# A change to a kernel

A Trainium2 kernel in raw Bass. Each change is traced through the code before it is run; then its result is given, and at the end why.

## The inputs

From the reference program:

~~~python
kernel_name = 'mk_adaln_d1_jaxref_r4_69b49a'
~~~

The reference program's inputs, by name, type and shape:

~~~text
L0_attn_out: float32 [4, 2048, 256]
L0_attn_Ww: float32 [256, 256]
L0_attn_Wr: float32 [256, 256]
L0_attn_decay: float32 [4]
L0_attn_log_alpha: float32 [4]
L0_ffn_w1_w: float32 [1024, 256]
L0_ffn_w1_s: float32 [1024]
L0_ffn_w2_w: float32 [1024, 256]
L0_ffn_w2_s: float32 [1024]
L0_ffn_h1_w: float32 [1024, 1024]
L0_ffn_h1_s: float32 [1024]
L0_ffn_h2_w: float32 [1024, 1024]
L0_ffn_h2_s: float32 [1024]
L0_ffn_w3_w: float32 [256, 1024]
L0_ffn_w3_s: float32 [256]
L0_c: float32 [4, 256]
L0_wmod: float32 [256, 1536]
~~~

## The kernel

This version passes the check below. Parts that the changes do not touch are left out, as marked.

~~~python
from contextlib import ExitStack
import numpy as np
import concourse.bass as bass
from concourse import mybir
F32 = mybir.dt.float32
F32R = mybir.dt.float32r
I32 = mybir.dt.int32
U16 = mybir.dt.uint16
ACT = mybir.ActivationFunctionType
ALU = mybir.AluOpType
AX = mybir.AxisListType
P = 128
B, T, D = 4, 2048, 256
H, DH, C = 4, 64, 64
HID = 1024
KT = D // P
HK = HID // P
NB = B // 2
NP = NB * (H // 2)
STEPS = T // C
TOK = NB * P
HB = C // 2
SB = 8
FS = SB - 1
MASKS = 3
PASS = 12
EPS = 1e-5
# ... lines 28 to 31 left out
BLOCKS = BLK_W3 + HK * KT
SLOT = 8
SLOTS = BLOCKS // SLOT
UNIT_SLOTS = 2
CO_E, CO_DIST, CO_ID = 0, 1, 2
CO_FIRST = CO_ID + P
CO_EYE = CO_FIRST
CO_SUB = CO_EYE + SB
CO_MASK = CO_SUB + HB // SB
CO_BLK = CO_MASK + MASKS * C
CO_UP = CO_BLK + 2
CO_TURN = CO_UP + C
CO_ROW = CO_TURN + P
CO_UNIT = CO_ROW + P
CO_N = CO_UNIT + HB
CHECKS = {0: (0,), 1: (1,), 2: (2, 3, 4, 5), 3: (6,), 4: (7,), 5: (8, 9, 10)}
WARM_START, WARM_CHAIN, WARM_FLAG, WARM_JUMP = 3, 4, 2, 3
ROUNDS_ACT = {2: (4, 5)} | {3 + k: (6 + k,) for k in range(11)}
ROUNDS_POOL = {0: (0, 2), 1: (1, 3)} | {5 + k: (17 + k,) for k in range(5)}
def constants():
    c = np.zeros((P, CO_N), np.float32)
    p = np.arange(P)[:, None]
    j, i = p % C, np.arange(C)[None, :]
    c[:, CO_ID:CO_ID + P] = np.eye(P)
    c[:, CO_EYE:CO_EYE + SB] = j % SB == np.arange(SB)[None, :]
    c[:, CO_SUB:CO_SUB + HB // SB] = j % HB // SB == np.arange(HB // SB)[None, :]
    c[:, CO_MASK:CO_MASK + C] = (j // SB == i // SB) & (j > i)
    c[:, CO_MASK + C:CO_MASK + 2 * C] = (j // HB == i // HB) & (j // SB < i // SB)
    c[:, CO_MASK + 2 * C:CO_MASK + 3 * C] = (j >= HB) & (i < HB)
    c[:, CO_BLK:CO_BLK + 2] = j // HB == np.arange(2)[None, :]
    c[:, CO_UP:CO_UP + C] = i > j
    c[:, CO_DIST] = np.abs(p[:, 0] - (C - 1))
    c[:, CO_TURN:CO_TURN + P] = (p // C == p.T // C) & (j + j.T == C - 1)
    c[C - 1, CO_ROW:CO_ROW + P] = 1.0
    c[:, CO_UNIT:CO_UNIT + HB] = j % HB == np.arange(HB)[None, :]
    c[:, CO_E] = np.e
    return c
def half(k):
    return slice(C * k, C * k + C)
def adaln_block(nc, x, wts, wv, wr, wmod, cT, scales, s3, decay, const, out):
    with ExitStack() as ctx:
        def sb(name, shape, dt=F32, c=ctx):
            return c.enter_context(nc.sbuf_tensor(name, [P] + list(shape), dt))
        def sem(name):
            return ctx.enter_context(nc.semaphore(name))
        def sems(name, n):
            return [sem(f"{name}{i}") for i in range(n)]
        main(nc, ctx, sb, sem, sems, x, wts, wv, wr, wmod, cT, scales, s3, decay, const, out)
def main(nc, ctx, sb, sem, sems, x, wts, wv, wr, wmod, cT, scales, s3, decay, const, out):
    pow_dram = nc.dram_tensor("decay_powers", (H, P), F32, kind="Internal").ap()
    duo = [ctx.enter_context(nc.psum_tensor(f"duo{i}", [P, 2, 512], F32)) for i in range(2)]
    solo = [ctx.enter_context(nc.psum_tensor(f"solo{i}", [P, 512], F32)) for i in range(2)]
    mlp = [ctx.enter_context(nc.psum_tensor(f"mlp{i}", [P, 512], F32)) for i in range(2)]
# ... lines 85 to 102 left out
    state = sb("state", [NP, 2, DH])
# ... lines 104 to 109 left out
    NPAIR = H // 2
    DEC_PAIR, DEC_ALL, DEC_ALPHA = slice(0, NPAIR), slice(NPAIR, NPAIR + H), slice(NPAIR + H, NPAIR + H + NPAIR)
    with ExitStack() as early:
        wmod_sb = sb("wmod_sb", [KT, 6 * D], F32, early)
# ... lines 114 to 132 left out
    wmod_in, hi_in = sems("wmod_in", 2), sems("hi_in", SLOTS // UNIT_SLOTS)
    exp_ready, gamma_ready, pow_ready = sem("exp_ready"), sem("gamma_ready"), sem("pow_ready")
    pow_turned, pow_row, pow_out, pow_in, pow_full = sem("pow_turned"), sem("pow_row"), sem("pow_out"), sem("pow_in"), sem("pow_full")
# ... lines 136 to 156 left out
    gram = sb("gram", [2, NP, C])
    intra = [sb(f"intra{i}", [2, NP, C]) for i in range(2)]
    rg = sb("rg", [NP, 2, C])
    near, cross, far = (sb(k, [2, NP, C]) for k in ("near", "cross", "far"))
# ... lines 161 to 174 left out
    x1 = [sb(f"x1_{i}", [NB, D]) for i in range(2)]
    st2 = sb("st2", [NB, 6])
    mv2 = sb("mv2", [NB, 2])
    ve2 = sb("ve2", [NB])
    rstd2 = sb("rstd2", [NB])
    xn2 = sb("xn2", [NB, D])
# ... lines 181 to 199 left out
    inv_ready, inv_t_ready, inv_moved, diag_ready = sem("inv_ready"), sem("inv_t_ready"), sem("inv_moved"), sem("diag_ready")
# ... lines 201 to 207 left out
    o_state_ready, oT_ready, ao_full, ao_scaled, x1_ready = sem("o_state_ready"), sem("oT_ready"), sem("ao_full"), sem("ao_scaled"), sem("x1_ready")
    ln2_stats, ln2_mv, ln2_ve, ln2_rstd, xn2_ready = (sem(k) for k in (
        "ln2_stats", "ln2_mv", "ln2_ve", "ln2_rstd", "xn2_ready"))
# ... lines 211 to 220 left out
    def listed(first, columns, between):
        items = list(first)
        for item in columns:
            items += [item] + between.get(item[:2], [])
        return items
    mixed = listed([("rg", 0, 0), ("start", 0, 1)], late + layers[:2 * HK], {
        ("l3", 0): [("norm2", 0, 0)],
        ("l3", 1): [("values", 0, 1), ("pred", 0, 0), ("gram", 0, 1), ("turn", 0, 0), ("intra", 0, 1), ("u", 0, 0)],
        ("l3", 2): [("fs", 0, 1)],
        ("l3", 3): [("fs", 1, 1)],
        ("l3", 4): [("fs", 2, 1)],
        ("l3", 5): [("ln2", 0, 0), ("fs", 3, 1)],
        ("l3", 6): [("ln2", 1, 0), ("expand", 0, 1)],
        ("l3", 7): [("parts", 0, 0), ("silu", 0, 0), ("y", 0, 0), ("y", 1, 0)],
        ("l1", 7): [("lead", 0, 0), ("far", 0, 1), ("stats", 0, 2)],
        ("l2", 0): [("old", 0, 0), ("norm", 0, 2)],
        ("l2", 1): [("keys", 0, 0)],
        ("l2", 2): [("join", 0, 0), ("square", 0, 2)],
        ("l2", 3): [("length", 0, 2)],
        ("l2", 4): [("n", 3, 1), ("state", 0, 0)],
        ("l2", 5): [("unit", 0, 2)],
        ("l2", 6): [("attn_out", 0, 0), ("residual", 0, 2)],
    })
    alone = [(*item, 0) if len(item) == 2 else item for item in (
        ("check", 0), ("ready", 0), ("start", 0), ("spread", 0), ("tables", 0), ("gram", 0), ("heads", 0), ("check", 1), ("values", 0), ("gates", 0), ("warm", WARM_CHAIN),
        ("intra", 0), ("fs", 0), ("fs", 1), ("fs", 2), ("fs", 3), ("expand", 0), ("far", 0), ("stats", 0, 1), ("check", 2), ("n", 1),
        ("n", 2), ("n", 3), ("norm", 0, 1), ("heads", 1), ("round", 0), ("square", 0, 1), ("length", 0, 1), ("check", 3), ("solve", 0), ("unit", 0, 1), ("wr", 0),
        ("keys", 0), ("check", 4), ("solve", 1), ("start", 0, 1), ("round", 1), ("residual", 0), ("state", 0), ("gram", 1, 1), ("rg", 0, 1), ("check", 5),
        ("attn_out", 0), ("values", 0, 1), ("pred", 0, 1), ("warm", WARM_FLAG))]
    opening = [(*item, 0) for item in (
        ("norm2", 0), ("turn", 0), ("flag", 0), ("flag", 1), ("ln2", 0), ("ln2", 1), ("u", 0), ("intra", 0), ("fs", 0), ("parts", 0), ("residual", 0),
        ("round", 2), ("silu", 0))]
    second = listed([], layers[:2 * HK], {
        ("l1", 0): [("fs", 1, 0)],
        ("l1", 2): [("fs", 2, 0)],
        ("l1", 4): [("fs", 3, 0), ("expand", 0, 0), ("far", 0, 0)],
        ("l1", 7): [("n", 1, 0), ("stats", 0, 1)],
        ("l2", 0): [("round", 3, 0), ("n", 2, 0), ("norm", 0, 1)],
        ("l2", 1): [("round", 4, 0), ("n", 3, 0), ("keys", 0, 0), ("square", 0, 1)],
        ("l2", 2): [("round", 5, 0)],
        ("l2", 3): [("round", 6, 0), ("solve", 0, 0), ("length", 0, 1)],
        ("l2", 4): [("round", 7, 0), ("old", 0, 0), ("solve", 1, 0), ("unit", 0, 1)],
        ("l2", 5): [("round", 8, 0), ("state", 0, 0)],
        ("l2", 6): [("round", 9, 0), ("attn_out", 0, 0), ("start", 0, 1), ("rg", 0, 1)],
        ("l2", 7): [("round", 10, 0), ("values", 0, 1), ("gram", 0, 1), ("intra", 0, 1), ("residual", 0, 1)],
    })
    third = listed([], late + layers[:2 * HK], {
        ("l3", 0): [("round", 11, 0), ("norm2", 0, 0), ("fs", 0, 0)],
        ("l3", 1): [("round", 12, 0), ("pred", 0, 0), ("turn", 0, 0), ("u", 0, 0), ("fs", 1, 0)],
        ("l3", 2): [("round", 13, 0), ("fs", 2, 0), ("stats", 0, 1)],
        ("l3", 3): [("fs", 3, 0)],
        ("l3", 4): [("ln2", 0, 0), ("expand", 0, 0), ("norm", 0, 1)],
        ("l3", 5): [("ln2", 1, 0)],
        ("l3", 6): [("n", 1, 0), ("far", 0, 0), ("residual", 0, 1), ("square", 0, 1)],
        ("l3", 7): [("parts", 0, 0), ("silu", 0, 0), ("length", 0, 1), ("n", 2, 0), ("y", 0, 0), ("unit", 0, 1), ("y", 1, 0), ("n", 3, 0)],
        ("l1", 0): [("start", 0, 1)],
        ("l1", 2): [("gram", 0, 1), ("intra", 0, 1)],
        ("l1", 4): [("fs", 0, 1)],
        ("l1", 5): [("fs", 1, 1)],
        ("l1", 6): [("fs", 2, 1)],
        ("l1", 7): [("solve", 0, 0), ("fs", 3, 1)],
        ("l2", 0): [("old", 0, 0), ("values", 0, 1), ("expand", 0, 1), ("keys", 0, 0)],
        ("l2", 1): [("solve", 1, 0), ("stats", 0, 2)],
        ("l2", 2): [("state", 0, 0), ("far", 0, 1)],
        ("l2", 3): [("n", 1, 1), ("norm", 0, 2)],
        ("l2", 4): [("square", 0, 2)],
        ("l2", 5): [("n", 2, 1), ("length", 0, 2)],
        ("l2", 6): [("unit", 0, 2)],
        ("l2", 7): [("n", 3, 1), ("attn_out", 0, 0), ("residual", 0, 2)],
    })
    def low_halves(words):
        return words.bitcast(U16).rearrange("p (n two) -> p two n", two=2)[:, 0, :]
    def walk(part, n, g, items):
        for name, k, ahead in items:
            a = n + ahead
            if isinstance(n, int):
                if (name, k, ahead) in late or name == "y":
                    happens = 2 <= n <= STEPS + 1
                elif name in ("l1", "l2", "norm2", "turn", "ln2", "parts", "silu"):
                    happens = 1 <= n <= STEPS
                else:
                    happens = a < STEPS
                if not happens:
                    continue
            part(name, k, a, (g + ahead) % 2)
    def of_step(name, k, n):
        return n - 1 if name == "l3" else n
    def begun(n, items):
        if items is mixed:
            return min(n + 2, STEPS) if isinstance(n, int) else n + 2
        return 3 if items is third else n + 1
    def first_step(step):
        step(0, 0, alone)
        step(1, 1, opening)
    def run(eng, step):
        step(1, 1, second)
        step(2, 0, third)
        passes = (STEPS - 5) // PASS
        with nc.Fori(0, passes, engines=(eng.engine,), hint_back_edge=True) as i:
            for j in range(PASS):
                step(PASS * i + 3 + j, (3 + j) % 2, mixed)
        for n in range(3 + PASS * passes, STEPS + 2):
            step(n, n % 2, mixed)
    def after(eng, semaphore, value):
        if not isinstance(value, int) or value > 0:
            eng.wait_ge(semaphore, value)
    def tokens(dram, c, t):
        rows = slice(t * C, (t + 1) * C) if isinstance(t, int) else bass.ds(t * C, C)
        return dram[c::2, rows, :].rearrange("b p d -> p b d")
    def second_one(a):
        return isinstance(a, int) and a == 1
    def x_of(a):
        return y if second_one(a) else xin
    def h_of(a):
        return x1[1] if second_one(a) else h
    def turned_h(a):
        return mlp[0][:] if second_one(a) else duo[0][:, 0, :]
    def turned_r(a):
        return mlp[1][:] if second_one(a) else duo[0][:, 1, :]
    def grams(a, e):
        bank = mlp[e] if second_one(a) else duo[1][:, e, :]
        return bank[:, 0:NP * (C + 1)].rearrange("p (q n) -> p q n", n=C + 1)
    gated = [mlp[0], mlp[1], solo[0]]
    def nth(n, k):
        return HK * n - (HK - 1 - k)
    blocks = [(q, c, e) for q in range(NP) for c, e in ((0, 0), (1, 1), (0, 1), (1, 0))]
    quarters = [(e, q, c, i) for e in range(2) for q in range(NP) for c in range(2) for i in range(2)]
    def quarter(c, i):
        return slice(C * c + HB * i, C * c + HB * i + HB)
    def of_head(ap):
        return ap.rearrange("p (k n) -> p k n", n=HB)
    pair_of = [(b, hp) for b in range(NB) for hp in range(H // 2)]
    UNITS = 3 * HK + 2 * NB
    unit = {key[:2]: u for u, key in enumerate(layers)} | {("y", b): 3 * HK + 2 * b for b in range(NB)}
    def units_done(m, u):
        return UNITS * m - (UNITS - 1 - u)
    def store_last(eng, c):
        for b in range(NB):
            eng.wait_ge(y_last[b], 1)
            eng.dma_start(tokens(out, c, STEPS - 1)[:, b:b + 1, :], y[half(c), b:b + 1, :]).then_inc(y_out, 16)
    with nc.Block() as block:
        @block.sync
        def _(sp):
            def load(parts):
                for dst, blk, count in parts:
                    sp.dma_start(w_full[:, dst:dst + count, :],
                                 wts[blk // SLOT].rearrange("p (b n) -> p b n", n=P)[:, blk % SLOT:blk % SLOT + count, :]).then_inc(w_in, 32 // len(parts))
            def load_layers(m):
                for k in range(HK):
# ... lines 370 to 380 left out
            def load_late(m):
                for k in range(HK):
                    if k == 0:
                        sp.wait_ge(l_full[1], nth(m, HK - 1))
                    else:
                        sp.wait_ge(l_full[2], nth(m, k - 1))
                    load([(0, BLK_H2 + HK * k, HK)])
            def load_last(m):
                for k in range(NB):
                    if k == 0:
                        sp.wait_ge(l_full[2], nth(m, HK - 1))
                    else:
                        sp.wait_ge(y_full[k - 1], m)
                    load([(0, BLK_W3, SLOT)])
                    sp.wait_ge(y_half[k], m)
                    load([(0, BLK_W3 + SLOT, SLOT)])
            def program(general):
                run(sp, lambda *args: step(general, *args))
            def keys(p):
                kg_rows = kg[p][:].rearrange("p (b q) e d -> p b (q e d)", b=NB)
                for c in range(2):
                    sp.dma_start(kg_rows[C * c + 1:C * c + C], r[C * c:C * c + C - 1]).then_inc(keys_in, 16)
                    sp.dma_start(kg_rows[C * c:C * c + 1], last[C * c:C * c + 1]).then_inc(keys_in, 16)
            def last_token(n):
                sp.wait_ge(keys_in, 64 * (n + 1))
                for c in range(2):
                    sp.dma_start(last[C * c:C * c + 1], r[C * c + C - 1:C * c + C]).then_inc(last_in, 16)
            def move_inverse(a):
                sp.wait_ge(inv_t_ready, a + 1)
                for c in range(2):
                    sp.dma_start(first_inv_t[half(1 - c)], square_t[half(c)]).then_inc(inv_moved, 16)
            def load_tokens(t):
                for c in range(2):
                    sp.dma_start(xin[half(c)], tokens(x, c, t)).then_inc(x_in, 16)
            def attention(a, p):
                sp.wait_ge(base_ready, a + 1)
                if not isinstance(a, int) or a + 1 < STEPS:
                    load_tokens(a + 1)
                sp.wait_ge(r_ready, a + 1)
                keys(p)
                last_token(a)
# ... lines 422 to 442 left out
                    attention(n + 1, 1 - g)
            sp.dma_start(dec[:], decay).then_inc(decay_in, 16)
            sp.dma_start(con[:, 0:CO_FIRST], const[:, 0:CO_FIRST]).then_inc(first_in, 16)
            load_tokens(0)
            sp.dma_start(con[:, CO_FIRST:CO_N], const[:, CO_FIRST:CO_N]).then_inc(const_in, 16)
            sp.wait_ge(wmod_in[1], 16)
            for i in range(SLOTS // UNIT_SLOTS):
                if i >= 2:
                    sp.wait_ge(hi_in[i - 2], 16 * UNIT_SLOTS)
                if i == 2:
                    sp.wait_ge(pow_out, 16)
                for u in range(UNIT_SLOTS * i, UNIT_SLOTS * (i + 1)):
                    sp.dma_start(w_raw[:, SLOT * u:SLOT * (u + 1), :].rearrange("p b n -> p (b n)"), wts[u]).then_inc(hi_in[i], 16)
                if i == 1:
                    for c in range(2):
                        sp.dma_start(y[half(c)], tokens(x, c, 1)).then_inc(x_next, 16)
                if i == 4:
                    sp.wait_ge(cleared, 1)
                    sp.wait_ge(r_ready, 1)
                    keys(0)
                if i == 6:
                    last_token(0)
            sp.wait_ge(base_ready, 1)
            load_tokens(2)
            sp.wait_ge(r_ready, 2)
            keys(1)
            last_token(1)
            sp.wait_ge(flag_set, 1)
# ... lines 471 to 477 left out
        def _(pool):
            def rsqrt(dst, src, done):
                pool.tensor_tensor(dst[:], src[:], minus_half[:, 0:src.shape[1]], ALU.pow).then_inc(done, 1)
            def stats(a):
                pool.wait_ge(ln1_ve, a + 1)
                rsqrt(rstd1, ve1, ln1_rstd)
            def length(a):
                pool.wait_ge(ss_floor, a + 1)
                rsqrt(rinv, ssm, rinv_ready)
            def masked(dst, mask, e):
                return pool.tensor_tensor(dst[:, e].rearrange("p (b q) n -> p b (q n)", b=NB),
                                          gram[:, e].rearrange("p (b q) n -> p b (q n)", b=NB),
                                          level_mask[:, mask, e].rearrange("p q n -> p (q n)").unsqueeze(1).to_broadcast([P, NB, P]), ALU.mult)
# ... lines 491 to 560 left out
            pool.wait_ge(pool_done, 3)
            pool.tensor_tensor(gam[:], con[:, CO_E:CO_E + 1].to_broadcast([P, 2 * NPAIR + H]), edec[:], ALU.pow).then_inc(exp_ready, 1)
            pool.memset(minus_half[:], -0.5).then_inc(pool_done, 1)
            pool.wait_ge(gamma_ready, 2)
            pool.tensor_tensor(powers[:], gam[:, DEC_ALL], con[:, CO_DIST:CO_DIST + 1].to_broadcast([P, H]), ALU.pow).then_inc(pow_ready, 1)
            pool.wait_ge(pool_done, 4)
            stats(0)
# ... lines 568 to 573 left out
        def _(act):
            def block_diagonal(a):
                act.wait_ge(rest_full, a + 1)
                after(act, own_full, a)
                after(act, mi_full, a)
                for i in range(2):
                    ins = act.activation(diag[:, :, HB * i:HB * (i + 1)], of_head(duo[1][:, 1, 0:2 * NP * HB]), ACT.Copy, scale=con[:, CO_BLK + i:CO_BLK + i + 1])
                ins.then_inc(diag_ready, 1)
            def new_values(a):
                act.wait_ge(vn_full, a + 1)
                act.copy(vn[:].rearrange("p q e n -> p (q e n)"), solo[1][:]).then_inc(vn_ready, 1)
            def step(n, g, items):
                def part(name, k, a, p):
# ... lines 587 to 598 left out
                    if name == "spread":
                        act.wait_ge(gate_done, 5)
                        act.copy(gate_cols[:].rearrange("p g k b n -> p (g k b) n"),
                                 gate_col[:].rearrange("p g k b -> p (g k b)").unsqueeze(2).to_broadcast([P, 2 * KT * B, C])).then_inc(gates_wide, 1)
                    if name == "gates":
                        for b in range(NB):
# ... lines 605 to 614 left out
                    if name == "gram":
                        act.wait_ge(gram_full, now)
                        after(act, far_ready, a)
                        for e in range(2):
                            act.copy(gram[:, e], grams(a, e)[:, :, 0:C]).then_inc(gram_ready[e], 1)
                    if name == "n" and k == 3:
                        block_diagonal(a)
# ... lines 622 to 642 left out
                    if name == "l1":
# ... lines 644 to 648 left out
                        for j in ([k - 1] if k > 0 else []) + ([k] if k == HK - 1 else []):
                            act.wait_ge(prod_ready, nth(n, j))
                            act.copy(act_hi[0][:, j, :], full[j % 3][:]).then_inc(l1_hi, 1)
                    if name in ("l2", "l3"):
                        layer, m = (1 if name == "l2" else 2), of_step(name, k, n)
                        act.wait_ge(l_full[layer], nth(m, k))
                        if k >= 2:
                            act.wait_ge(l_ready[layer], nth(m, k - 2))
                        else:
                            act.wait_ge(l_ready[layer - 1], nth(m, HK - 2 + k))
                        s = scale_sb[:, layer + 1, k:k + 1]
                        act.activation(full[k % 2][:], mlp[k % 2][:, 0:TOK], ACT.Gelu, scale=s)
                        act.activation(act_hi[layer % 2][:, k, :], mlp[k % 2][:, 0:TOK], ACT.Gelu, scale=s).then_inc(l_act[layer], 1)
                walk(part, n, g, items)
            act.dma_start(cT_sb[:], cT).then_inc(c_in, 16)
            for i, cols in enumerate((slice(0, 2 * D), slice(2 * D, 6 * D))):
                act.dma_start(wmod_sb[:, :, cols], wmod[:, :, cols]).then_inc(wmod_in[i], 16)
            act.wait_ge(c_in, 16)
            act.activation(scB[:].rearrange("p k b n -> p (k b) n"), cT_sb[:].rearrange("p k b -> p (k b)").unsqueeze(2).to_broadcast([P, KT * B, C]),
                           ACT.Silu).then_inc(spread_done, 1)
            act.activation(scT[:], cT_sb[:], ACT.Silu).then_inc(spread_done, 1)
            for dst, src in ((s3_sb[:], s3), (scale_sb[:], scales), (wv_sb[:], wv), (wr_turned[half(0)], wr[half(1)]), (wr_turned[half(1)], wr[half(0)])):
                act.dma_start(dst, src).then_inc(small_in, 16)
            act.wait_ge(pow_row, 1)
            act.dma_start(pow_dram, pow_row_sb[0:H, :]).then_inc(pow_out, 16)
            act.wait_ge(mod_full, 2)
            act.copy(sa[:, 1, :], duo[1][:, 1, 0:D])
            act.activation(ca1[:, 1, :], duo[1][:, 1, D:2 * D], ACT.Identity, bias=1.0).then_inc(shift_ready, 1)
            act.wait_ge(pow_out, 16)
            for c in range(2):
                shifted = bass.AP(pow_dram.tensor, pow_dram.offset, [[1, C], [P, H], [1, C]])
                act.dma_start(hank[half(c)], shifted).then_inc(pow_in, 16)
            first_step(step)
            run(act, step)
            store_last(act, 1)
        @block.vector
        def _(dve):
            def norm_stats(src, st, mv, ve, count, stats_done, mv_done, ve_done):
                for b in range(NB):
                    ins = dve.bn_stats(st[:, b, :], src[:, b, :])
                ins.then_inc(stats_done, 1)
                dve.wait_ge(const_in, 16)
                dve.wait_ge(stats_done, count)
                for b in range(NB):
                    ins = dve.bn_aggr(mv[:, b, :], st[:, b, :])
                ins.then_inc(mv_done, 1)
                dve.wait_ge(mv_done, count)
                dve.tensor_scalar(ve[:], mv[:, :, 1], EPS, None, ALU.add).then_inc(ve_done, 1)
            def norm(name, nxt):
                a = nxt - 1
                if name == "stats":
                    if second_one(a):
                        dve.wait_ge(x_next, 32)
                    else:
                        dve.wait_ge(x_in, 32 * nxt - 32 if not isinstance(a, int) or a > 1 else 32)
                    norm_stats(x_of(a), st1, mv1, ve1, nxt, ln1_stats, ln1_mv, ln1_ve)
                if name == "norm":
                    dve.wait_ge(ln1_rstd, nxt)
                    if not second_one(a):
                        after(dve, base_ready, nxt - 1)
                    h_a, x_a = h_of(a), x_of(a)
                    for b in range(NB):
                        ins = dve.scalar_tensor_tensor(h_a[:, b, :], x_a[:, b, :], mv1[:, b, 0:1], ca1[:, b, :], ALU.subtract, ALU.mult)
                    ins.then_inc(h_mid, 1)
                    dve.wait_ge(h_mid, nxt)
                    for b in range(NB):
                        ins = dve.scalar_tensor_tensor(h_a[:, b, :], h_a[:, b, :], rstd1[:, b:b + 1], sa[:, b, :], ALU.mult, ALU.add)
                    ins.then_inc(h_ready, 1)
                if name == "square":
                    dve.wait_ge(h_ready, nxt)
                    after(dve, last_in, 32 * (nxt - 1))
                    dve.tensor_tensor(r[:], h_of(a)[:], h_of(a)[:], ALU.mult).then_inc(sq_ready, 1)
                    dve.wait_ge(sq_ready, nxt)
                    dve.tensor_reduce(ss[:], r[:].rearrange("p b (h d) -> p (b h) d", h=H), AX.X, ALU.add).then_inc(ss_ready, 1)
                    dve.wait_ge(ss_ready, nxt)
                    dve.tensor_scalar(ssm[:], ss[:], 1e-24, None, ALU.max).then_inc(ss_floor, 1)
                if name == "unit":
                    dve.wait_ge(rinv_ready, nxt)
                    dve.tensor_tensor(r[:].rearrange("p b (h d) -> p (b h) d", h=H), h_of(a)[:].rearrange("p b (h d) -> p (b h) d", h=H),
                                      rinv[:].unsqueeze(2).to_broadcast([P, NB * H, DH]), ALU.mult).then_inc(r_ready, 1)
            def first_part(a):
                dve.wait_ge(first_full, a + 1)
                dve.transpose(square_t[:].rearrange("p k n -> p (k n)"), duo[1][:, 0, 0:2 * NP * HB]).then_inc(square_turned, 1)
                dve.tensor_tensor(first_two[:], first_inv_t, of_head(duo[1][:, 0, 2 * NP * HB:4 * NP * HB]), ALU.subtract).then_inc(first_ready, 1)
                dve.wait_ge(const_in, 16)
                dve.wait_ge(square_turned, a + 1)
                dve.tensor_tensor(square_t[:], square_t[:], con[:, CO_UNIT:CO_UNIT + HB].unsqueeze(1).to_broadcast([P, 2 * NP, HB]),
                                  ALU.add).then_inc(square_ready, 1)
            def step_part(a):
                dve.wait_ge(step_full, a + 1)
                dve.tensor_copy(step_nt[:].rearrange("p k n -> p (k n)"), duo[0][:, 0, 0:2 * NP * HB])
                dve.transpose(step_n.rearrange("p k n -> p (k n)"), duo[0][:, 0, 0:2 * NP * HB]).then_inc(step_ready, 1)
            def step(n, g, items):
                def low_part(layer, k):
                    dve.tensor_tensor(act_lo[layer % 2][:, k, :], full[k % 2][:], act_hi[layer % 2][:, k, :].bitcast(F32),
                                      ALU.subtract).then_inc(l_ready[layer], 1)
                def part(name, k, a, p):
# ... lines 746 to 765 left out
                    if name == "keys":
                        dve.wait_ge(keys_in, 64 * now)
                        by_head = kg[p][:].rearrange("p (b q) e d -> p b (q e) d", b=NB)
                        dve.tensor_tensor(by_head, by_head,
                                          tail_decay[:].unsqueeze(1).unsqueeze(3).to_broadcast([P, NB, H, DH]), ALU.mult).then_inc(kg_ready, 1)
                    if name == "intra":
                        if items is alone:
# ... lines 773 to 790 left out
                    if name == "fs" and k > 0:
                        for j in (2 * k - 1, 2 * k):
# ... lines 793 to 795 left out
                            dve.wait_ge(term_ready[j - 1], 2 * now - 1)
                            dve.tensor_tensor(sub_term[:], sub_row[:], low[:, :, j:j + 1].to_broadcast([P, 2 * NP, SB]), ALU.mult).then_inc(term_ready[j - 1], 1)
                            dve.wait_ge(term_ready[j - 1], 2 * now)
                            dve.tensor_tensor(sub[:], sub[:], sub_term[:], ALU.subtract).then_inc(sub_ready[j], 1)
# ... lines 800 to 815 left out
                    if name == "state":
# ... lines 817 to 824 left out
                        else:
# ... lines 826 to 828 left out
                            dve.tensor_tensor(s, s, change, ALU.add).then_inc(state_ready, 1)
                    if name == "attn_out":
                        xo = x1[g]
                        dve.wait_ge(base_ready, now)
                        dve.wait_ge(ao_full, now)
                        dve.tensor_tensor(xo[:], duo[1][:, 0, :].rearrange("p (b n) -> p b n", b=NB),
                                          ga, ALU.mult).then_inc(ao_scaled, 1)
                        dve.wait_ge(ao_scaled, now)
                        dve.tensor_tensor(xo[:], xo[:], base[p][:], ALU.add).then_inc(x1_ready, 1)
                        dve.wait_ge(x1_ready, now)
                        norm_stats(xo, st2, mv2, ve2, now, ln2_stats, ln2_mv, ln2_ve)
                    if name == "norm2":
                        dve.wait_ge(ln2_rstd, n)
                        for b in range(NB):
                            ins = dve.scalar_tensor_tensor(xn2[:, b, :], x1[1 - g][:, b, :], mv2[:, b, 0:1], rstd2[:, b:b + 1].to_broadcast([P, D]),
                                                           ALU.subtract, ALU.mult)
                        ins.then_inc(xn2_ready, 1)
                    if name == "parts":
                        dve.wait_ge(h2_ready, KT * n)
                        flat = h2[:].rearrange("p k b n -> p k (b n)")
                        dve.tensor_copy(xh[:], flat).then_inc(xh_ready, 1)
                        dve.wait_ge(xh_ready, n)
                        dve.tensor_tensor(xl[:], flat, xh[:].bitcast(F32), ALU.subtract).then_inc(xl_ready, 1)
                    if name == "l1":
                        dve.wait_ge(l_act[0], nth(n, k))
                        if k >= 3:
                            dve.wait_ge(l_ready[0], nth(n, k - 3))
                        up, s = gated[k % 3][:, TOK:2 * TOK], scale_sb[:, 1, k:k + 1]
                        dve.scalar_tensor_tensor(full[k % 3][:], up, s, gate[k % 2][:], ALU.mult, ALU.mult).then_inc(prod_ready, 1)
                    if name in ("l2", "l3"):
                        layer, m = (1 if name == "l2" else 2), of_step(name, k, n)
                        dve.wait_ge(l_act[layer], nth(m, k))
# ... lines 861 to 874 left out
            def tables():
# ... lines 876 to 886 left out
                ins.then_inc(tables_ready, 1)
            def heads():
                dve.wait_ge(pow_full, 2)
                for e in range(2):
                    for c in range(2):
                        row_pow = solo[1][half(e), e * NPAIR * C:(e + 1) * NPAIR * C].rearrange("p (q n) -> p q n", n=C)
                        ins = dve.tensor_copy(head_decay[half(e), :, c, :], row_pow)
                ins.then_inc(heads_ready, 1)
            def flag(k):
                if k == 0:
                    dve.wait_ge(checked, SLOTS // UNIT_SLOTS)
                    dve.tensor_reduce(any_low[:], slot_low[:], AX.X, ALU.max).then_inc(flag_col, 1)
                if k == 1:
                    dve.wait_ge(flag_row, 1)
                    dve.tensor_reduce(row_low[0:1, :], duo[1][0:1, 1, 0:P], AX.X, ALU.max).then_inc(flag_col, 1)
                    dve.wait_ge(flag_col, 2)
                    dve.tensor_scalar(flag_i[0:1, :], row_low[0:1, :], 0.0, None, ALU.is_gt).then_inc(flag_set, 1)
            def columns():
                dve.wait_ge(col_full, 1)
                for k in range(KT):
                    dve.tensor_copy(sbm[:, k, :], mlp[0][:, B * k:B * k + B])
                    ins = dve.tensor_scalar(cb1[:, k, :], mlp[0][:, B * (KT + k):B * (KT + k + 1)], 1.0, None, ALU.add)
                ins.then_inc(cols_ready, 1)
            def gates():
# ... lines 911 to 919 left out
                dve.wait_ge(gate_done, 3)
                dve.tensor_tensor(g, size, sign, ALU.mult).then_inc(gate_done, 1)
                dve.wait_ge(gate_done, 4)
                dve.wait_ge(small_in, 5 * 16)
                dve.tensor_tensor(gate_col[:, 1], gate_col[:, 1], s3_sb[:].unsqueeze(2).to_broadcast([P, KT, B]), ALU.mult).then_inc(gate_done, 1)
            dve.wait_ge(exp_ready, 1)
            dve.tensor_scalar(gam[:, 0:NPAIR + H], gam[:, 0:NPAIR + H], 1.0, None, ALU.add).then_inc(gamma_ready, 1)
            dve.wait_ge(gamma_ready, 1)
            dve.reciprocal(gam[:, 0:NPAIR + H], gam[:, 0:NPAIR + H]).then_inc(gamma_ready, 1)
            norm("stats", 1)
            dve.wait_ge(pow_turned, 1)
            dve.tensor_copy(pow_row_sb[0:H, :], solo[1][0:H, 0:P]).then_inc(pow_row, 1)
            dve.wait_ge(mod_full, 1)
            dve.tensor_copy(sa[:, 0, :], duo[1][:, 0, 0:D])
            dve.tensor_scalar(ca1[:, 0, :], duo[1][:, 0, D:2 * D], 1.0, None, ALU.add).then_inc(shift_ready, 1)
            dve.wait_ge(shift_ready, 2)
            norm("norm", 1)
            norm("square", 1)
            columns()
            gates()
            dve.wait_ge(cleared, 1)
            norm("unit", 1)
            first_step(step)
            run(dve, step)
        @block.tensor
        def _(pe):
            def program(general):
                run(pe, lambda *args: step(general, *args))
            def first_term(m, c, to):
                return pe.matmul(of_head(duo[0][half(to), 0, 0:2 * NP * HB])[:, m, :], cross[half(c), m // NP, m % NP, :], inv[half(c), m, :], start=True, stop=True)
            def square_and_term(m, rows):
                return pe.matmul(duo[1][rows, 0, :].rearrange("p (t k n) -> p t k n", t=2, n=HB)[:, :, m, :], step_nt[rows, m, :],
                                 step_and_inv[rows, :, m, :], start=True, stop=True)
            def inner(m, c):
                return pe.matmul(of_head(duo[0][half(c), 1, 2 * NP * HB:4 * NP * HB])[:, m, :], far[half(c), m // NP, m % NP, :],
                                 diag[half(c), m, HB:C], start=True, stop=True)
            def own(p, m, c):
                e, (b, hp) = m // NP, pair_of[m % NP]
                hd = 2 * hp + e
                return pe.matmul(solo[1][half(c), m % NP * P + DH * e:m % NP * P + DH * e + DH], diag[half(c), m, :],
                                 v[p][half(c), b, hd * DH:(hd + 1) * DH], start=m == 0, stop=m == 2 * NP - 1)
            def old_state(b, hp, c, e):
                q, col = b * (H // 2) + hp, NP * DH + (2 * hp + c) * C
                return pe.matmul(duo[1][half(1 - e), b, col:col + C], state[half(e), q, c, :], rg[half(e), q, c, :], start=True, stop=True)
            def corner(m, e, q, c):
                return pe.matmul(solo[1][quarter(c, 1), q * P + DH * e:q * P + DH * e + DH], mi[quarter(c, 0), m, :],
                                 vn[quarter(c, 0), q, e, :], start=False, stop=True, skip_group_check=True)
            def warm(count, bank):
                for _ in range(count):
                    pe.matmul(bank, o_state[:, 0, :], o_state[:].rearrange("p q n -> p (q n)"), start=True, stop=True)
            def step(general, n, g, items):
                def weights_in(m, u):
                    pe.wait_ge(w_in, 32 * units_done(m, u))
                def product(dst, w, parts, is_first, is_last):
                    for i, part in enumerate(parts):
                        general_ops = (w[1], part.bitcast(F32)) if general else (w[0], part)
                        mm = pe.matmul(dst, *general_ops, start=is_first and i == 0, stop=is_last and i == 1)
                    return mm
# ... lines 978 to 1049 left out
                def part(name, k, a, p):
# ... lines 1051 to 1060 left out
                        last_layer(1, False, range(HK // 2, HK))
                    if name == "gates":
                        pe.wait_ge(cols_ready, 1)
                        pe.wait_ge(gates_wide, 1)
                        for b in range(NB):
                            for i in range(2 * KT):
                                mm = pe.transpose(mlp[b][:, i * P:(i + 1) * P], gate_cols[:, i // KT, i % KT, 2 * b:2 * b + 2, :].rearrange("p b n -> p (b n)"), ident)
                            mm.then_inc(gates_spread, 1)
                    if name == "warm":
                        warm(k, duo[0][:, 0, :] if k == WARM_CHAIN else duo[1][:, 1, :])
                    if name == "flag" and k == 0:
                        pe.wait_ge(flag_col, 1)
                        pe.transpose(duo[1][0:1, 1, 0:P], any_low[:], ident).then_inc(flag_row, 1)
                    if name == "ready":
                        pe.wait_ge(small_in, 5 * 16)
                    if name == "tables":
                        pe.wait_ge(pow_in, 32)
                        pe.wait_ge(const_in, 16)
                        flat = hank[:].rearrange("p h n -> p (h n)")
                        pe.matmul(solo[0][:, 0:H * C], con[:, CO_TURN:CO_TURN + P], flat, start=True, stop=True).then_inc(pow_full, 1)
                    if name == "heads" and k == 0:
                        flat = hank[:].rearrange("p h n -> p (h n)")
                        pe.matmul(solo[1][:, 0:H * C], con[:, CO_ROW:CO_ROW + P], flat, start=True, stop=True).then_inc(pow_full, 1)
# ... lines 1084 to 1111 left out
                    if name == "gram":
# ... lines 1113 to 1116 left out
                        if items is second:
                            pe.wait_ge(ao_scaled, a)
                        for q, c, e in blocks:
                            mm = pe.matmul(grams(a, e)[half(c), q, :], rT[p][half(e), q, c, 0:C], rT[p][half(e), q, c, :], start=True, stop=True)
                        mm.then_inc(gram_full, 1)
                    if name == "pred":
# ... lines 1123 to 1127 left out
                        for q, c, e in blocks:
                            mm = pe.matmul(duo[0][half(c), e, q * DH:(q + 1) * DH], rT[p][half(e), q, c, 0:C],
                                           state[half(e), q, c, :], start=True, stop=True)
                        mm.then_inc(pred_full, 1)
                    if name == "n":
                        pe.wait_ge(const_in, 16)
                        if k == 1:
                            pe.wait_ge(cross_ready, now)
                            pe.wait_ge(inv_ready, now)
                            if items is third:
                                pe.wait_ge(state_ready, a)
                        if k == 2:
                            pe.wait_ge(step_ready, now)
                            pe.wait_ge(inv_t_ready, now)
                        if k == 3:
                            pe.wait_ge(square_ready, now)
                            pe.wait_ge(first_ready, now)
                        for m in range(2 * NP) if k == 1 else ():
                            for c in range(2):
                                mm = first_term(m, c, c)
                        for e, q, c, i in quarters if k > 1 else ():
                            rows, m = quarter(c, i), e * NP + q
                            if k == 2:
                                mm = square_and_term(m, rows)
# ... lines 1152 to 1242 left out
            def shift(b):
                for k in range(KT):
                    mm = pe.matmul(duo[1][:, b, :], scB[:, k, 2 * b:2 * b + 2, :].rearrange("p b n -> p (b n)"), wmod_sb[:, k, 0:2 * D],
                                   start=k == 0, stop=k == KT - 1)
                mm.then_inc(mod_full, 1)
            pe.wait_ge(warm_set, 1)
            warm(WARM_START, mlp[1][:])
            pe.wait_ge(spread_done, 1)
            pe.wait_ge(wmod_in[0], 16)
            shift(0)
            pe.wait_ge(pow_ready, 1)
            pe.transpose(solo[1][0:H, 0:P], powers[:], ident).then_inc(pow_turned, 1)
            shift(1)
            pe.wait_ge(spread_done, 2)
            pe.wait_ge(wmod_in[1], 16)
            for q, col in enumerate([c * D + k * P for c in (3, 4, 2, 5) for k in range(KT)]):
                for k in range(KT):
# ... lines 1260 to 1269 left out
INPUTS = ("x", "wts", "wv", "wr", "wmod", "cT", "scales", "s3", "decay", "const")
def kernel(**inputs):
# ... lines 1272 to 1274 left out
    def turned(w):
        o, i = w.shape
        return w.reshape(o // P, P, i // P, P).transpose(3, 0, 2, 1).reshape(P, -1, P)
# ... lines 1278 to 1296 left out
    aps = [nc.dram_tensor(f"in_{k}", arrays[k].shape, F32, kind="ExternalInput").ap() for k in INPUTS]
    out = nc.dram_tensor("out_y", (B, T, D), F32, kind="ExternalOutput").ap()
# ... lines 1299 to 1302 left out
~~~

## The check

Each version is built for the chip and then run in the instruction-level simulator with its race detector on. The run must end, and the outputs must be finite and agree with the reference within bounds. A version can fail by a data race, a semaphore race, a deadlock, NaN or inf, wrong values, a read of memory that it has not written, or a refusal by the build. The simulator fills memory that was never written with NaN and refuses most reads of bytes that still belong to an earlier tile.

## Change 1, to the kernel above

~~~diff
--- before.py
+++ after.py
@@ -44,8 +44,8 @@
 CO_ROW = CO_TURN + P
 CO_UNIT = CO_ROW + P
 CO_N = CO_UNIT + HB
-CHECKS = {0: (0,), 1: (1,), 2: (2, 3, 4, 5), 3: (6,), 4: (7,), 5: (8, 9, 10)}
-WARM_START, WARM_CHAIN, WARM_FLAG, WARM_JUMP = 3, 4, 2, 3
+CHECKS = {0: (0,), 1: (1,), 2: (2, 3, 4), 3: (5,), 4: (6,), 5: (7, 8, 9, 10)}
+WARM_START, WARM_CHAIN, WARM_LINK, WARM_FLAG, WARM_JUMP = 3, 4, 1, 2, 3
 ROUNDS_ACT = {2: (4, 5)} | {3 + k: (6 + k,) for k in range(11)}
 ROUNDS_POOL = {0: (0, 2), 1: (1, 3)} | {5 + k: (17 + k,) for k in range(5)}
 def constants():
@@ -244,16 +244,16 @@
     alone = [(*item, 0) if len(item) == 2 else item for item in (
         ("check", 0), ("ready", 0), ("start", 0), ("spread", 0), ("tables", 0), ("gram", 0), ("heads", 0), ("check", 1), ("values", 0), ("gates", 0), ("warm", WARM_CHAIN),
         ("intra", 0), ("fs", 0), ("fs", 1), ("fs", 2), ("fs", 3), ("expand", 0), ("far", 0), ("stats", 0, 1), ("check", 2), ("n", 1),
-        ("n", 2), ("n", 3), ("norm", 0, 1), ("heads", 1), ("round", 0), ("square", 0, 1), ("length", 0, 1), ("check", 3), ("solve", 0), ("unit", 0, 1), ("wr", 0),
-        ("keys", 0), ("check", 4), ("solve", 1), ("start", 0, 1), ("round", 1), ("residual", 0), ("state", 0), ("gram", 1, 1), ("rg", 0, 1), ("check", 5),
-        ("attn_out", 0), ("values", 0, 1), ("pred", 0, 1), ("warm", WARM_FLAG))]
+        ("warm", WARM_LINK), ("n", 2), ("warm", WARM_LINK), ("n", 3), ("heads", 1), ("warm", WARM_LINK), ("norm", 0, 1), ("round", 0), ("square", 0, 1), ("length", 0, 1),
+        ("solve", 0), ("check", 3), ("unit", 0, 1), ("wr", 0), ("keys", 0), ("solve", 1), ("start", 0, 1), ("check", 4), ("round", 1), ("residual", 0), ("state", 0),
+        ("gram", 1, 1), ("rg", 0, 1), ("intra", 0, 1), ("check", 5), ("fs", 0, 1), ("attn_out", 0), ("values", 0, 1), ("pred", 0, 1), ("warm_end", WARM_FLAG))]
     opening = [(*item, 0) for item in (
-        ("norm2", 0), ("turn", 0), ("flag", 0), ("flag", 1), ("ln2", 0), ("ln2", 1), ("u", 0), ("intra", 0), ("fs", 0), ("parts", 0), ("residual", 0),
+        ("norm2", 0), ("turn", 0), ("fs", 1), ("flag", 0), ("u", 0), ("flag", 1), ("ln2", 0), ("ln2", 1), ("parts", 0), ("residual", 0),
         ("round", 2), ("silu", 0))]
     second = listed([], layers[:2 * HK], {
-        ("l1", 0): [("fs", 1, 0)],
-        ("l1", 2): [("fs", 2, 0)],
-        ("l1", 4): [("fs", 3, 0), ("expand", 0, 0), ("far", 0, 0)],
+        ("l1", 0): [("fs", 2, 0)],
+        ("l1", 2): [("fs", 3, 0)],
+        ("l1", 4): [("expand", 0, 0), ("far", 0, 0)],
         ("l1", 7): [("n", 1, 0), ("stats", 0, 1)],
         ("l2", 0): [("round", 3, 0), ("n", 2, 0), ("norm", 0, 1)],
         ("l2", 1): [("round", 4, 0), ("n", 3, 0), ("keys", 0, 0), ("square", 0, 1)],
@@ -262,31 +262,29 @@
         ("l2", 4): [("round", 7, 0), ("old", 0, 0), ("solve", 1, 0), ("unit", 0, 1)],
         ("l2", 5): [("round", 8, 0), ("state", 0, 0)],
         ("l2", 6): [("round", 9, 0), ("attn_out", 0, 0), ("start", 0, 1), ("rg", 0, 1)],
-        ("l2", 7): [("round", 10, 0), ("values", 0, 1), ("gram", 0, 1), ("intra", 0, 1), ("residual", 0, 1)],
+        ("l2", 7): [("round", 10, 0), ("values", 0, 1), ("norm2", 0, 1), ("gram", 0, 1), ("intra", 0, 1), ("residual", 0, 1)],
     })
     third = listed([], late + layers[:2 * HK], {
-        ("l3", 0): [("round", 11, 0), ("norm2", 0, 0), ("fs", 0, 0)],
+        ("l3", 0): [("round", 11, 0), ("fs", 0, 0)],
         ("l3", 1): [("round", 12, 0), ("pred", 0, 0), ("turn", 0, 0), ("u", 0, 0), ("fs", 1, 0)],
         ("l3", 2): [("round", 13, 0), ("fs", 2, 0), ("stats", 0, 1)],
         ("l3", 3): [("fs", 3, 0)],
-        ("l3", 4): [("ln2", 0, 0), ("expand", 0, 0), ("norm", 0, 1)],
-        ("l3", 5): [("ln2", 1, 0)],
+        ("l3", 4): [("ln2", 0, 0), ("expand", 0, 0)],
+        ("l3", 5): [("ln2", 1, 0), ("norm", 0, 1)],
         ("l3", 6): [("n", 1, 0), ("far", 0, 0), ("residual", 0, 1), ("square", 0, 1)],
         ("l3", 7): [("parts", 0, 0), ("silu", 0, 0), ("length", 0, 1), ("n", 2, 0), ("y", 0, 0), ("unit", 0, 1), ("y", 1, 0), ("n", 3, 0)],
         ("l1", 0): [("start", 0, 1)],
         ("l1", 2): [("gram", 0, 1), ("intra", 0, 1)],
-        ("l1", 4): [("fs", 0, 1)],
-        ("l1", 5): [("fs", 1, 1)],
-        ("l1", 6): [("fs", 2, 1)],
-        ("l1", 7): [("solve", 0, 0), ("fs", 3, 1)],
-        ("l2", 0): [("old", 0, 0), ("values", 0, 1), ("expand", 0, 1), ("keys", 0, 0)],
-        ("l2", 1): [("solve", 1, 0), ("stats", 0, 2)],
-        ("l2", 2): [("state", 0, 0), ("far", 0, 1)],
-        ("l2", 3): [("n", 1, 1), ("norm", 0, 2)],
-        ("l2", 4): [("square", 0, 2)],
-        ("l2", 5): [("n", 2, 1), ("length", 0, 2)],
-        ("l2", 6): [("unit", 0, 2)],
-        ("l2", 7): [("n", 3, 1), ("attn_out", 0, 0), ("residual", 0, 2)],
+        ("l1", 5): [("stats", 0, 2)],
+        ("l1", 7): [("solve", 0, 0)],
+        ("l2", 0): [("old", 0, 0), ("values", 0, 1), ("fs", 0, 1), ("keys", 0, 0)],
+        ("l2", 1): [("solve", 1, 0), ("fs", 1, 1)],
+        ("l2", 2): [("state", 0, 0), ("fs", 2, 1)],
+        ("l2", 3): [("fs", 3, 1), ("expand", 0, 1), ("far", 0, 1)],
+        ("l2", 4): [("n", 1, 1), ("attn_out", 0, 0), ("norm", 0, 2)],
+        ("l2", 5): [("square", 0, 2), ("residual", 0, 2)],
+        ("l2", 6): [("n", 2, 1), ("length", 0, 2), ("unit", 0, 2)],
+        ("l2", 7): [("n", 3, 1)],
     })
     def low_halves(words):
         return words.bitcast(U16).rearrange("p (n two) -> p two n", two=2)[:, 0, :]
@@ -449,8 +447,8 @@
             for i in range(SLOTS // UNIT_SLOTS):
                 if i >= 2:
                     sp.wait_ge(hi_in[i - 2], 16 * UNIT_SLOTS)
-                if i == 2:
-                    sp.wait_ge(pow_out, 16)
+                if i == 1:
+                    sp.wait_ge(pow_in, 32)
                 for u in range(UNIT_SLOTS * i, UNIT_SLOTS * (i + 1)):
                     sp.dma_start(w_raw[:, SLOT * u:SLOT * (u + 1), :].rearrange("p b n -> p (b n)"), wts[u]).then_inc(hi_in[i], 16)
                 if i == 1:
@@ -661,12 +659,12 @@
                         act.activation(act_hi[layer % 2][:, k, :], mlp[k % 2][:, 0:TOK], ACT.Gelu, scale=s).then_inc(l_act[layer], 1)
                 walk(part, n, g, items)
             act.dma_start(cT_sb[:], cT).then_inc(c_in, 16)
-            for i, cols in enumerate((slice(0, 2 * D), slice(2 * D, 6 * D))):
-                act.dma_start(wmod_sb[:, :, cols], wmod[:, :, cols]).then_inc(wmod_in[i], 16)
+            act.dma_start(wmod_sb[:, :, 0:2 * D], wmod[:, :, 0:2 * D]).then_inc(wmod_in[0], 16)
             act.wait_ge(c_in, 16)
             act.activation(scB[:].rearrange("p k b n -> p (k b) n"), cT_sb[:].rearrange("p k b -> p (k b)").unsqueeze(2).to_broadcast([P, KT * B, C]),
                            ACT.Silu).then_inc(spread_done, 1)
             act.activation(scT[:], cT_sb[:], ACT.Silu).then_inc(spread_done, 1)
+            act.dma_start(wmod_sb[:, :, 2 * D:6 * D], wmod[:, :, 2 * D:6 * D]).then_inc(wmod_in[1], 16)
             for dst, src in ((s3_sb[:], s3), (scale_sb[:], scales), (wv_sb[:], wv), (wr_turned[half(0)], wr[half(1)]), (wr_turned[half(1)], wr[half(0)])):
                 act.dma_start(dst, src).then_inc(small_in, 16)
             act.wait_ge(pow_row, 1)
@@ -838,9 +836,9 @@
                         dve.wait_ge(x1_ready, now)
                         norm_stats(xo, st2, mv2, ve2, now, ln2_stats, ln2_mv, ln2_ve)
                     if name == "norm2":
-                        dve.wait_ge(ln2_rstd, n)
+                        dve.wait_ge(ln2_rstd, a)
                         for b in range(NB):
-                            ins = dve.scalar_tensor_tensor(xn2[:, b, :], x1[1 - g][:, b, :], mv2[:, b, 0:1], rstd2[:, b:b + 1].to_broadcast([P, D]),
+                            ins = dve.scalar_tensor_tensor(xn2[:, b, :], x1[1 - p][:, b, :], mv2[:, b, 0:1], rstd2[:, b:b + 1].to_broadcast([P, D]),
                                                            ALU.subtract, ALU.mult)
                         ins.then_inc(xn2_ready, 1)
                     if name == "parts":
@@ -926,9 +924,9 @@
             dve.tensor_scalar(gam[:, 0:NPAIR + H], gam[:, 0:NPAIR + H], 1.0, None, ALU.add).then_inc(gamma_ready, 1)
             dve.wait_ge(gamma_ready, 1)
             dve.reciprocal(gam[:, 0:NPAIR + H], gam[:, 0:NPAIR + H]).then_inc(gamma_ready, 1)
-            norm("stats", 1)
             dve.wait_ge(pow_turned, 1)
             dve.tensor_copy(pow_row_sb[0:H, :], solo[1][0:H, 0:P]).then_inc(pow_row, 1)
+            norm("stats", 1)
             dve.wait_ge(mod_full, 1)
             dve.tensor_copy(sa[:, 0, :], duo[1][:, 0, 0:D])
             dve.tensor_scalar(ca1[:, 0, :], duo[1][:, 0, D:2 * D], 1.0, None, ALU.add).then_inc(shift_ready, 1)
@@ -1067,7 +1065,9 @@
                                 mm = pe.transpose(mlp[b][:, i * P:(i + 1) * P], gate_cols[:, i // KT, i % KT, 2 * b:2 * b + 2, :].rearrange("p b n -> p (b n)"), ident)
                             mm.then_inc(gates_spread, 1)
                     if name == "warm":
-                        warm(k, duo[0][:, 0, :] if k == WARM_CHAIN else duo[1][:, 1, :])
+                        warm(k, duo[0][:, 1, :])
+                    if name == "warm_end":
+                        warm(k, duo[1][:, 1, :])
                     if name == "flag" and k == 0:
                         pe.wait_ge(flag_col, 1)
                         pe.transpose(duo[1][0:1, 1, 0:P], any_low[:], ident).then_inc(flag_row, 1)
~~~

### Trace

1. The diff, hunk by hunk.
- `CHECKS` is regrouped, and `WARM_LINK` = 1 is new.
- `alone`: three one-matmul warms are added; `heads 1`, the solves and the checks move; `intra` and `fs 0` of step 1 move in from `opening`. `fs 1` goes into `opening`.
- `second`: `fs 2`, `fs 3` move up, and `("norm2", 0, 1)` is added at l2 7.
- `third`: `norm2` is removed; `norm (0,1)` moves one slot; the step 3 `fs` chain moves to l2 0..3; `n 1` goes to l2 4, `attn_out` from l2 7 to l2 4, `n 2` to l2 6, and `n 3` stays at l2 7.
- Sync queue: `pow_in` >= 32 at i == 1 replaces `pow_out` >= 16 at i == 2.
- Activation queue: the second `wmod` DMA is issued after the two Silu activations.
- Vector: `norm2` uses `a` and `p`; `norm("stats", 1)` goes after the `pow_row` copy.
- Tensor: `warm` writes `duo[0][:, 1, :]`, and the new `warm_end` writes `duo[1][:, 1, :]`.

2. `CHECKS`. Units 0..10 are all covered: 0 | 1 | 2,3,4 | 5 | 6 | 7..10. That is eleven, in the same ascending order as before. `flag(0)` still waits `checked` for SLOTS // UNIT_SLOTS, after check 5. The loads reach unit 10 after `keys(0)` and `last_token(0)`. Those need `r_ready` 1, which comes from `norm("unit", 1)` before `first_step`. No cycle shows.

3. Can the wait on `pow_in` >= 32 close a circle? Activation issues those two DMAs after `pow_row`, `mod_full` 2 and `pow_out` 16. `pow_row` needs `pow_turned`, which needs `pow_ready`, `gamma_ready` and `exp_ready`. `mod_full` 2 needs `wmod_in[0]` and `spread_done`. The loads of step 0's tokens, `dec` and `con` are all issued before the loop. Nothing in the chain needs unit 1 or later, so it ends. It is also a stronger wait than the old one, since the `pow_in` DMAs are issued after `pow_out` completes, and it comes earlier.

4. The `wmod` DMA. Activation waits `c_in`, runs the two Silus, then issues `wmod_in[1]`. Sync and Tensor wait for that semaphore, and nothing before it on Activation needs it. This closes. Moving `norm("stats", 1)` after the `solo[1]` copy changes no count: `ln1_stats`, `ln1_mv` and `ln1_ve` still reach 1, and the pool queue's `stats(0)` comes after `pow_ready`.

5. `norm2` for a = 2. `walk` tests 1 <= n <= STEPS with n = 1, so it happens. In `second`, g = 1, so p = 0, the wait is `ln2_rstd` >= 2, and the source is `x1[1]`. `attn_out` at n = 1, g = 1 writes `xo = x1[1]` at l2 6, before this. The old call, at n = 2 and g = 0, read `x1[1 - 0]`, the same tensor. In `opening`, n = 1 gives p = 1 and `x1[0]`, which `attn_out` at n = 0 wrote. `xn2` is rewritten while Tensor's `turn` of step 1 is far behind: its MLP fed the l1 and l2 items that Vector already waited for through `l_act`. `xn2_ready` stays 1, 2, 3. This is sound.

6. Warms. o_state is [P, NP, P], so the moving operand is 4 * 128 = 512 fp32, which is one bank. In `alone`, `duo[0][:, 1, :]` first holds the turned r of step 0. `gram 0` reads `rT` and comes earlier on Tensor, so that bank should have been evacuated. The links sit after n 1, n 2 and n 3. n 1 writes `duo[0][:, 0]`, n 2 writes `duo[1][:, 0]`, and `block_diagonal` reads `duo[1][:, 1]`. None is `duo[0][:, 1]`. `inner` writes columns 256..511 of `duo[0][:, 1]` from `diag`, so it belongs after n 3; its call site is left out, and the solves follow the last link. Step 1's turns go to `mlp[0]` and `mlp[1]`. `warm_end` writes the bank that the old WARM_FLAG used. No overlap is found.

7. `intra` of step 1 in `alone`. Vector's code has `if items is alone:` and the body is left out. Before, only a = 0 took it, now a = 1 takes it too. If the branch holds one-time work such as `tables()`, it would be repeated on a `solo[0]` that may have changed. Those lines are left out, so this stays open and carries only some doubt.

8. `third`, n = 2, g = 0. The new order on every queue is: l2 3, fs 3 / expand / far (step 3), l2 4, n 1 (step 3), attn_out (step 2), norm, l2 5, square, l2 6, n 2 (step 3), l2 7, n 3. The old order put n 1, n 2 and n 3 of step 3 all before `attn_out` of step 2. So which bank do they share? `attn_out`'s result is read by Vector as `duo[1][:, 0, :]` in `dve.tensor_tensor(xo[:], duo[1][:, 0, :]..., ga, ALU.mult).then_inc(ao_scaled, 1)`. n 2 writes `pe.matmul(duo[1][rows, 0, :]...)` in `square_and_term`, which is the same bank, all four quadrants. Tensor writes ao for step 2, then two items later writes n 2 for step 3 over it.

9. What orders Vector's read (`ao_scaled` reaching 3) before that write? n 2 waits `step_ready` >= 4 and `inv_t_ready` >= 4. `step_ready` comes from `step_part(3)`, which waits `step_full`, the result of n 1. Vector's call site is left out. Activation's counterpart runs `block_diagonal` at k == 3, the item whose matmuls it consumes, so `step_part` most likely sits in item n 1, ahead of `attn_out` on Vector. Then `step_ready` 4 says nothing about `ao_scaled`. The inverse comes from fs and expand, earlier still.

10. Do the MLP items between them order it? Tensor's l2 6 reuses `mlp[0]`, which needs Activation's Gelu of l2 4. That Gelu waits `l_ready[1]` for k = 2. Vector's `low_part` for l2 2 is before `attn_out`. Even `l_ready` of l2 4 is before it; only l2 5's would prove it. Weight waits go through `w_in` and depend on Sync, whose printed `load_late` waits on `l_full` from Tensor. No chain from the `ao_scaled` instruction to n 2 appears. The explicit guard `if items is second: pe.wait_ge(ao_scaled, a)` in gram covers only the move into `duo[1]` in `second`; no such wait stands in the printed n block.

11. Consequence. Vector first waits `base_ready` 3 and `ao_full` 3, then reads 512 columns, while Tensor may start `square_and_term` in the same bank. The Trainium skill's PSUM page states that a Tensor write and a Vector read of one bank and quadrant at once is a collision, so a semaphore must separate them. Here none is seen.

12. Remaining `third` moves. `norm` for step 4 waits `base_ready` 4, whose residual is at l3 6, earlier. Its square, length and unit keep their order. `residual (0,2)` after norm is in order. These close.

13. Weighing. The strongest finding is the unguarded reuse of `duo[1][:, 0]` by n 2 of step 3 after `attn_out` of step 2. It rests on Vector's hidden placement of `step_part`; if that sat in item n 2, the order would hold. The `items is alone` branch is a lesser doubt. The forecast is a data race in PSUM.

Verdict before the run: it fails with a data race (chance of passing: 36 in 100).

### Result

The version failed with a data race.

~~~text
PsumBankConflict: PSUM bank conflict (core 0): PE WRITE(duo1) and the earlier DVE READ(duo1) both use PSUM bank 2, partitions 0-31, and nothing orders them: the earlier instruction is DVE instruction #291 and engine PE is only synchronized with DVE instructions through #290.
Prior Instruction I-7294 : DVE TensorTensor wait:S[ao_full]>=3 out=[dt.float32@x1_0_set:[[512, 128], [1, 512]]] in=[dt.float32@duo1_set:[[1024, 128], [1, 512]], dt.float32@mods_set+512:[[2048, 128], [1024, 2], [1, 256]]] op=AluOpType.mult  update:S[ao_scaled]++1
Current Instruction I-27508 :  PE Matmult wait:S[inv_t_ready]>=4 out=[dt.float32@duo1_set:[[1024, 32], [256, 2], [1, 32]]] in=[dt.float32@step_and_inv_set:[[512, 32], [256, 2], [1, 32]], dt.float32@step_nt_set:[[256, 32], [1, 32]]] start_tensor_calc=True stop_tensor_calc=True tile_size=(32, 32) tile_position=(0, 0) 
~~~

## Trying a fix

Step 8 found it. DVE's `ao_scaled` multiply, at `ao_full` >= 3, reads `duo1` bank 0 (PSUM bank 2). PE's `inv_t_ready` >= 4 matmul is n 2 of step 3, which needs `ao_scaled` >= 3. DVE #290 is known to PE, #291 is not.

~~~diff
--- before.py
+++ after.py
@@ -1140,4 +1140,6 @@
                             pe.wait_ge(step_ready, now)
                             pe.wait_ge(inv_t_ready, now)
+                            if items is third:
+                                pe.wait_ge(ao_scaled, a)
                         if k == 3:
                             pe.wait_ge(square_ready, now)
~~~

For a = 3 the wait asks for `ao_scaled` 3, made by `attn_out` of step 2 at l2 4, two items earlier on both queues, so no circle shows. For a = 2 it asks for 2, reached in `second`; the next increment hangs on a later `ao_full`. Every quadrant of n 2 follows the wait. The remaining risk is a second race from the many other moves, hidden so far behind this one. Chance of passing: 77 in 100.

The patched version passed the check.

The passing run confirms that the added wait orders the two accesses, and that no second fault stood behind them in the simulator; the patched version was not run on a chip. The patch cures the fault and keeps the new order of `third`. It gives up the overlap of step 3's n 2 with Vector's read. At a = 2 the wait adds nothing, since `second` already supplied it. Moving ("attn_out", 0, 0) behind ("n", 3, 1), where it stood before, would take back part of the change. Placing it between ("n", 2, 1) and ("n", 3, 1) would raise a new question, since `first_part` on Vector reads n 2's result in the same bank and the printed wait on `first_ready` stands in n 3.

## Why change 1 failed

The rule is on the Trainium skill's PSUM page: two engines in one bank and quadrant must be kept apart by a semaphore. Before the change ("n", 2, 1) stood at ("l2", 5) and ("attn_out", 0, 0) at ("l2", 7), so this write came earlier on Tensor than the output matmuls and needed no wait for the read. A chip would be exposed too: an overlap there raises `PSUM_COLLISION` and can corrupt the read.

The trace in hindsight. The forecast was right, and by the real cause. Steps 8 and 9 decided it: they name the bank, `ao_scaled` reaching 3 and the waits of 4. Step 10 ruled out the MLP items as an accidental order.

Step 9 rested on a guess about where `step_part` is called; the message's "only synchronized with DVE instructions through #290" fits it. Step 11 took the absence of a guard from a partly hidden n block, which the result and the added wait confirm. Step 7's doubt about `if items is alone:` rested on left-out lines. The patched version keeps that second visit at a = 1 and passes, so in the simulator it is harmless.

To carry over. When a schedule table moves a PSUM reader's item ahead of another step's matmul into the same bank and quadrant, list the waits on Tensor up to that matmul and check that one of them can only be met after the read: for example, it is raised by the read itself, by a later compute instruction or an explicit drain on the reader's engine, or by another engine that has itself waited for one of these.
